# A change to a kernel

A Trainium2 kernel in Tile. Each change is traced through the code before it is run; then its result is given, and at the end why.

## The inputs

From the reference program:

~~~python
kernel_name = 'mk_seq_postln_d1_jaxref_r4_360aa1'
_drawn_inputs = setup_inputs
def setup_inputs(seed: int=0):
    np.random.seed(seed)
    _w = jnp.asarray
    def _L0_attn_setup():
        import math
        import jax, jax.numpy as jnp
        import numpy as np
        EPS_SUM = 1e-07
        EPS_NORM = 1e-12
        def _l2norm(x, axis):
            n = jnp.sqrt(jnp.sum(x * x, axis=axis, keepdims=True))
            return x / jnp.maximum(n, EPS_NORM)
        key = jax.random.key(seed)
        ks = jax.random.split(key, 5)
        b, N, C = (4, 1024, 256)
        x = jax.random.normal(ks[0], (b, N, C), dtype=jnp.float32)
        Wqkv = jax.random.normal(ks[1], (C, 3 * C), dtype=jnp.float32) / math.sqrt(C)
        bqkv = jax.random.normal(ks[2], (3 * C,), dtype=jnp.float32) * 0.01
        Wln = jax.random.normal(ks[3], (C, C), dtype=jnp.float32) / math.sqrt(C)
        bln = jax.random.normal(ks[4], (C,), dtype=jnp.float32) * 0.01
        return {'x': x, 'Wqkv': Wqkv, 'bqkv': bqkv, 'Wln': Wln, 'bln': bln}
    _L0_attn_in = _L0_attn_setup()
    def _L0_ffn_setup():
        import jax, jax.numpy as jnp
        import numpy as np
        B, S, D = (4, 1024, 256)
        E, H = (16, 128)
        key = jax.random.key(seed)
        k0, k1, k2, k3 = jax.random.split(key, 4)
        std = 1.0 / np.sqrt(D)
        input_tensor = jax.random.normal(k0, (B, S, D), dtype=jnp.float32)
        expert_sel = jax.random.normal(k1, (E, D), dtype=jnp.float32) * std
        keys = jax.random.normal(k2, (E, D, H), dtype=jnp.float32) * std
        values = jax.random.normal(k3, (E, H, D), dtype=jnp.float32) * (1.0 / np.sqrt(E * H))
        return {'input_tensor': input_tensor, 'expert_sel': expert_sel, 'keys': keys, 'values': values}
    _L0_ffn_in = _L0_ffn_setup()
    _d = {'L0_attn_x': _L0_attn_in['x'], 'L0_attn_Wqkv': _L0_attn_in['Wqkv'], 'L0_attn_bqkv': _L0_attn_in['bqkv'], 'L0_attn_Wln': _L0_attn_in['Wln'], 'L0_attn_bln': _L0_attn_in['bln'], 'L0_ffn_expert_sel': _L0_ffn_in['expert_sel'], 'L0_ffn_keys': _L0_ffn_in['keys'], 'L0_ffn_values': _L0_ffn_in['values']}
    _x0 = _d['L0_attn_x']
    _d['L0_attn_x'] = jax.random.normal(jax.random.fold_in(jax.random.key(seed), 1), (8, 1024, 256), dtype=_x0.dtype)
    del _x0
    return _d
def setup_inputs(seed=0):
    import zlib
    import numpy as np
    out = dict(_drawn_inputs(seed))
    spreads = {}
    factors = {'L0_attn_bln': 8.0}
    for name, (base, spread) in spreads.items():
        noise = np.random.default_rng([zlib.crc32(name.encode()), seed]).standard_normal(out[name].shape)
        drawn = base * np.exp(spread * noise) if base else spread * noise
        out[name] = jnp.asarray(drawn.astype(out[name].dtype))
    for name, factor in factors.items():
        out[name] = (out[name] * factor).astype(out[name].dtype)
    return out
~~~

## The kernel

This version passes the check below. Lines that stand in the diff are not repeated here, as marked.

~~~python
import math
from contextlib import ExitStack
import concourse.bass as bass
import concourse.tile as tile
from concourse import bass_isa, mybir
from concourse._compat import with_exitstack
F32 = mybir.dt.float32
FR = mybir.dt.float32r
AF = mybir.ActivationFunctionType
ALU = mybir.AluOpType
AX = mybir.AxisListType
ADD = bass_isa.ReduceOp.add
P = 128
D = 256
CH = 512
NE = 16
EPS_SUM = 1e-7
EPS_LN = 1e-5
LAG = 2
def f(ap):
    return ap.bitcast(F32)
@with_exitstack
def attn_ffn_kernel(ctx, tc, x, xT, wqkv, wvT, wln, bcols, bqkv, selT, keys, values, outT):
    nc = tc.nc
    NTOK = x.shape[0]
    NCHK = NTOK // CH
    SEQ = 1024
    PER_B = SEQ // CH
    const = ctx.enter_context(tc.tile_pool(name="const", bufs=1))
    sb = ctx.enter_context(tc.tile_pool(name="sb", bufs=1))
    ps = ctx.enter_context(tc.tile_pool(name="ps", bufs=1, space=bass.MemoryType.PSUM))
    dram = ctx.enter_context(tc.tile_pool(name="dram", bufs=2, space=bass.MemoryType.DRAM))
    nc.scalar.preload_act_table_set("natural_log_exp_and_others")
    def cst(val, nm):
        t = const.tile([P, 1], F32, tag=nm, name=nm)
        nc.vector.memset(t, val)
        return t
# ... lines 38 to 98 stand in the diff
        m = sb.tile([P, 4], F32, tag="tiny", name="cm", bufs=8)
        nc.vector.tensor_reduce(m[:, :n], src, AX.X, ALU.add)
        nc.vector.tensor_scalar(m[:, :n], m[:, :n], -1.0 / D, None, ALU.mult)
        for k in range(n):
# ... lines 103 to 110 stand in the diff
    nc.vector.tensor_reduce(bm, brow[:, :, :D], AX.X, ALU.add)
# ... lines 112 to 179 stand in the diff
                i = 0
                for k in range(2):
# ... lines 182 to 189 stand in the diff
            )
            for j in range(2):
                tt = 2 * g + j
                nc.scalar.activation(
                    k2[:, tt, :], k2[:, tt, :], AF.Square, bias=c_zero, accum_out=s[:, tt : tt + 1]
                )
            sg = s[:, 2 * g : 2 * g + 2]
            nc.vector.tensor_scalar(sg, sg, EPS_SUM, None, ALU.add)
            nc.vector.reciprocal(sg, sg)
            for j in range(2):
                tt = 2 * g + j
                nc.vector.tensor_scalar(k2[:, tt, :], k2[:, tt, :], s[:, tt : tt + 1], None, ALU.mult)
            nc.scalar.copy(kh[:, 2 * g : 2 * g + 2, :], kk)
# ... lines 203 to 213 stand in the diff
            if first:
                nc.gpsimd.tensor_tensor(acc[:, i, :], src[:, 0, :], src[:, 1, :], ALU.add)
# ... lines 216 to 221 stand in the diff
            i = 0
            for tt in range(4):
                dcol = slice(dt * P, (dt + 1) * P)
                for w, r in passes3(nh[c][:, tt, dcol], nl[c][:, tt, dcol], kh[:, tt, :], kl[:, tt, :]):
                    mm(pa[:, dt * D : (dt + 1) * D], w, r, i == 0, i == 11)
                    i += 1
# ... lines 228 to 258 stand in the diff
        nc.vector.tensor_scalar(kn, cs[:, 2:4], 1e-24, None, ALU.max)
        nc.scalar.activation(ky, kn, AF.Ln, bias=c_zero, scale=2.0**40)
        nc.scalar.activation(ky, ky, AF.Exp, bias=c_20ln2, scale=-0.5)
        nc.vector.scalar_tensor_tensor(ka, kn, -0.5, ky, ALU.mult, ALU.mult)
        nc.vector.tensor_tensor(ka, ka, ky, ALU.mult)
        nc.vector.scalar_tensor_tensor(ky, ka, 1.5, ky, ALU.add, ALU.mult)
        nc.vector.tensor_scalar(ky, ky, 1.0 / math.sqrt(SEQ), None, ALU.mult)
        pm = att_ps()
        h = sb.tile([P, 2, D], FR, tag="mh", name=f"mh{b}", bufs=1)
        l = sb.tile([P, 2, D], FR, tag="ml", name=f"ml{b}", bufs=1)
        mt = tmp2(f"mt{b}")
        for ct in range(2):
            cols = slice(ct * P, (ct + 1) * P)
            o = slice(ct * D, (ct + 1) * D)
            i = 0
            for k in range(2):
                for w, r in passes3(ah[:, k, cols], al[:, k, cols], wvlh[:, k, :], wvll[:, k, :]):
                    mm(pm[:, o], w, r, i == 0, i == 5)
                    i += 1
        for ct in range(2):
            o = slice(ct * D, (ct + 1) * D)
            nc.vector.scalar_tensor_tensor(
                mt[:, o], bvlbc, cs[:, ct : ct + 1], pm[:, o], ALU.mult, ALU.add
            )
            nc.vector.tensor_scalar(mt[:, o], mt[:, o], ky[:, ct : ct + 1], None, ALU.mult)
        mv = mt.rearrange("p (k c) -> p k c", k=2)
        nc.scalar.copy(h, mv)
# ... lines 286 to 297 stand in the diff
            ops = []
            for k in range(2):
                ops += passes3(wyh[:, k, cols], wyl[:, k, cols], xh[c][:, k, :], xl[c][:, k, :])
            for k in range(2):
# ... lines 302 to 377 stand in the diff
        mm(pb[:, :D], bvrep[:, k, :], wlc[:, k, :], k == 0, k == 1)
    bvlbc = const.tile([P, D], F32, tag="bvlbc", name="bvlbc")
    nc.vector.tensor_copy(bvlbc, pb[:, :D])
    for jt in range(2):
        for k in range(2):
            mm(
                pb[:, D + jt : D + jt + 1], wlc[:, k, jt * P : (jt + 1) * P],
                bc[:, 4 + k : 5 + k], k == 0, k == 1,
            )
    by = const.tile([P, 2], F32, tag="by", name="by")
    bls = const.tile([P, 1], F32, tag="bls", name="bls")
    blt = const.tile([P, 1], F32, tag="blt", name="blt")
    nc.vector.tensor_tensor(bls, bc[:, 6:7], bc[:, 7:8], ALU.add)
# ... lines 391 to 404 stand in the diff
    vwl = const.tile([P, NE, D], FR, tag="vwl", name="vwl")
    def load_expert_weights(g):
        es = slice(4 * g, 4 * g + 4)
# ... lines 408 to 425 stand in the diff
        sel = sb.tile([P, 1, CH], F32, tag="selb", name=f"selb{c}_{e}", bufs=4)
        nc.sync.dma_start(out=sel, in_=selt[c][e : e + 1, :].partition_broadcast(P))
        hp = ps.tile([P, CH], F32, tag="h", name=f"h{c}_{e}", bufs=3)
        i = 0
        for k in range(2):
            for w, r in passes3(kwh[:, e, k, :], kwl[:, e, k, :], ych[c][:, k, :], ycl[c][:, k, :]):
                mm(hp, w, r, i == 0, i == 5)
                i += 1
        nc.vector.scalar_tensor_tensor(hp, hp, 0.0, sel[:, 0, :], ALU.max, ALU.mult)
        a = sb.tile([P, CH], FR, tag="sh", name=f"sh{c}_{e}", bufs=2)
        b = sb.tile([P, CH], FR, tag="sl", name=f"sl{c}_{e}", bufs=2)
        nc.scalar.copy(a, hp)
        nc.vector.tensor_tensor(b, hp, f(a), ALU.subtract)
        sh[c, e], sl[c, e] = a, b
    def ffn2(c, e):
        if e == 0:
            wps[c] = [ps.tile([P, CH], F32, tag=f"w{v}", name=f"w{v}_{c}", bufs=1) for v in range(2)]
        a, b = sh.pop((c, e)), sl.pop((c, e))
        for v in range(2):
            cols = slice(v * P, (v + 1) * P)
            for i, (w, r) in enumerate(passes3(vwh[:, e, cols], vwl[:, e, cols], a, b)):
# ... lines 447 to 480 stand in the diff
        if i < len(work):
            c, e = work[i]
            if e == 0:
                if units is not None:
                    for _ in units:
# ... lines 486 to 497 stand in the diff
    from concourse.bass_utils import run_bass_kernel_spmd
    g = {k[3:]: np.asarray(v) for k, v in inputs.items()}
    x = g["attn_x"]
    B, N, C = x.shape
    arrays = {
        "x": np.ascontiguousarray(x.reshape(B * N, C)),
        "xT": np.ascontiguousarray(x.reshape(B * N, C).T),
        "wqkv": np.ascontiguousarray(g["attn_Wqkv"]),
        "wvT": np.ascontiguousarray(g["attn_Wqkv"][:, 2 * C :].T),
        "wln": np.ascontiguousarray(g["attn_Wln"]),
        "bcols": np.ascontiguousarray(
            np.concatenate([g["attn_bqkv"], g["attn_bln"]]).reshape(8, P).T
        ),
        "bqkv": np.ascontiguousarray(g["attn_bqkv"]),
        "selT": np.ascontiguousarray(g["ffn_expert_sel"].T),
        "keys": np.ascontiguousarray(g["ffn_keys"]),
        "values": np.ascontiguousarray(g["ffn_values"]),
    }
    nc = bacc.Bacc("TRN2", target_bir_lowering=False, num_devices=1)
    args = [nc.dram_tensor(k, a.shape, mybir.dt.from_np(a.dtype), kind="ExternalInput").ap() for k, a in arrays.items()]
    o = nc.dram_tensor("outT", (C, B * N), F32, kind="ExternalOutput").ap()
    with tile.TileContext(nc, schedule_with_timeline_sim=True) as tc:
        attn_ffn_kernel(tc, *args, o)
    r = run_bass_kernel_spmd(nc, [arrays], core_ids=[0])
    return np.ascontiguousarray(r.results[0]["outT"].T).reshape(B, N, C)
~~~

## The check

Each version is built for the chip and then run in the instruction-level simulator with its race detector on. The run must end, and the outputs must be finite and agree with the reference within bounds. A version can fail by a data race, a semaphore race, a deadlock, NaN or inf, wrong values, a read of memory that it has not written, or a refusal by the build. The simulator fills memory that was never written with NaN and refuses most reads of bytes that still belong to an earlier tile. Tile gives a tile its slot at its first write; tiles of one tag take their slots in the order in which the code first writes them, while other ready work may be reordered; a deadlock over slots is found when the kernel is built.

## Change 1, to the kernel above

~~~diff
--- before.py
+++ after.py
@@ -38,61 +38,67 @@
     c_zero = cst(0.0, "c_zero")
     c_eps = cst(EPS_SUM, "c_eps")
     c_20ln2 = cst(20.0 * math.log(2.0), "c_20ln2")
-    def att_ps():
-        return ps.tile([P, CH], F32, tag="att", name="att", bufs=3)
+    def att_ps(tag="att"):
+        return ps.tile([P, CH], F32, tag=tag, name=tag + "_t", bufs=1 if tag[0] == "w" else 3)
     def tmp4(nm):
-        return sb.tile([P, 2, CH], F32, tag="t4", name=nm, bufs=4)
+        return sb.tile([P, 2, CH], F32, tag="t4", name=nm, bufs=6)
     def tmp2(nm):
-        return sb.tile([P, CH], F32, tag="t2", name=nm, bufs=4)
+        return sb.tile([P, CH], F32, tag="t2", name=nm, bufs=3)
     def mm(out, lhsT, rhs, start, stop):
         nc.tensor.matmul(out, lhsT, rhs, start=start, stop=stop)
     def passes3(ah, al, bh, bl):
         return [(ah, bh), (ah, bl), (al, bh)]
-    def colsum(sq, nm):
-        pre = tmp2(nm + "_pre")
-        nc.gpsimd.tensor_tensor(pre, sq[:, 0, :], sq[:, 1, :], ALU.add)
-        tot = tmp2(nm + "_tot")
-        nc.gpsimd.partition_all_reduce(tot, pre, P, ADD)
-        return tot
+    def colsum(sq, scr, fast, tag="att"):
+        if fast:
+            t = att_ps(tag)
+            for k in range(2):
+                mm(t, ones, sq[:, k, :], k == 0, k == 1)
+            return t
+        nc.gpsimd.tensor_tensor(scr[:, 0, :], sq[:, 0, :], sq[:, 1, :], ALU.add)
+        nc.gpsimd.partition_all_reduce(scr[:, 1, :], scr[:, 0, :], P, ADD)
+        return scr[:, 1, :]
     def rsqrt_newton(v, y, n):
         a = tmp2("rs_a")
         nc.vector.scalar_tensor_tensor(a[:n], v, -0.5, y, ALU.mult, ALU.mult)
         nc.vector.tensor_tensor(a[:n], a[:n], y, ALU.mult)
         nc.vector.scalar_tensor_tensor(y, a[:n], 1.5, y, ALU.add, ALU.mult)
-    xh, xl, nh, nl = {}, {}, {}, {}
-    def load(c):
-        xf = sb.tile([P, 2, CH], F32, tag="ld4", name=f"xf{c}", bufs=2)
+    xf, xh, xl, nf, nh, nl = {}, {}, {}, {}, {}, {}
+    def fetch(c):
+        t = sb.tile([P, 2, CH], F32, tag="ld4", name=f"xf{c}", bufs=2)
         nc.sync.dma_start(
-            out=xf, in_=xT.rearrange("(k p) n -> p k n", p=P)[:, :, c * CH : (c + 1) * CH]
+            out=t, in_=xT.rearrange("(k p) n -> p k n", p=P)[:, :, c * CH : (c + 1) * CH]
         )
-        h = sb.tile([P, 2, CH], FR, tag="xh", name=f"xh{c}", bufs=3)
-        l = sb.tile([P, 2, CH], FR, tag="xl", name=f"xl{c}", bufs=3)
-        nc.scalar.copy(h, xf)
-        nc.gpsimd.tensor_tensor(l, xf, f(h), ALU.subtract)
+        xf[c] = t
+    def split_x(c, eng):
+        t = xf.pop(c)
+        h = sb.tile([P, 2, CH], FR, tag="xh", name=f"xh{c}", bufs=2)
+        l = sb.tile([P, 2, CH], FR, tag="xl", name=f"xl{c}", bufs=2)
+        nc.scalar.copy(h, t)
+        eng.tensor_tensor(l, t, f(h), ALU.subtract)
         xh[c], xl[c] = h, l
-    def load_nat(c):
-        xf = sb.tile([P, 4, D], F32, tag="ld4", name=f"nf{c}", bufs=2)
+    def fetch_nat(c):
+        t = sb.tile([P, 4, D], F32, tag="ld4", name=f"nf{c}", bufs=2)
         nc.sync.dma_start(
-            out=xf, in_=x[c * CH : (c + 1) * CH, :].rearrange("(t p) d -> p t d", p=P)
+            out=t, in_=x[c * CH : (c + 1) * CH, :].rearrange("(t p) d -> p t d", p=P)
         )
-        h = sb.tile([P, 4, D], FR, tag="nh", name=f"nh{c}", bufs=1)
-        l = sb.tile([P, 4, D], FR, tag="nl", name=f"nl{c}", bufs=1)
-        nc.scalar.copy(h, xf)
-        nc.gpsimd.tensor_tensor(l, xf, f(h), ALU.subtract)
+        nf[c] = t
+    def split_nat(c, eng, tags=("nh", "nl"), bufs=1):
+        t = nf.pop(c)
+        h = sb.tile([P, 4, D], FR, tag=tags[0], name=f"nh{c}", bufs=bufs)
+        l = sb.tile([P, 4, D], FR, tag=tags[1], name=f"nl{c}", bufs=bufs)
+        nc.scalar.copy(h, t)
+        eng.tensor_tensor(l, t, f(h), ALU.subtract)
         nh[c], nl[c] = h, l
-    load(0)
-    bc = const.tile([P, 8], F32, tag="bc", name="bc")
-    nc.sync.dma_start(out=bc, in_=bcols)
-    def stage(src):
-        t = sb.tile([P, 2, CH], F32, tag="ld4", name="stg", bufs=2)
+    def stage(src, nm):
+        t = tmp4(nm)
         v = t[:, :, :D]
         nc.sync.dma_start(out=v, in_=src)
         return v
-    def split(src, nm, shape, heng=None, leng=None):
+    def split(src, nm, shape):
         h = const.tile(shape, FR, tag=nm + "h", name=nm + "h")
         l = const.tile(shape, FR, tag=nm + "l", name=nm + "l")
         nc.scalar.copy(h, src)
-        (leng or nc.vector).tensor_tensor(l, src, f(h), ALU.subtract)
+        nc.vector.tensor_tensor(l, src, f(h), ALU.subtract)
         return h, l
     def center_rows(dst, src):
         n = src.shape[1]
@@ -103,8 +109,22 @@
             nc.vector.tensor_scalar(dst[:, k, :], src[:, k, :], m[:, k : k + 1], None, ALU.add)
     def wpart(i):
         return wqkv.rearrange("(k p) n -> p k n", p=P)[:, :, i * D : (i + 1) * D]
-    brow = sb.tile([P, 2, CH], F32, tag="ld4", name="brow", bufs=2)
+    sk_ = stage(wpart(1), "sk")
+    fetch(0)
+    brow = tmp4("brow")
     nc.sync.dma_start(out=brow[:, :, :D], in_=bqkv[: 2 * D].rearrange("(k n) -> k n", k=2).partition_broadcast(P))
+    bc = const.tile([P, 8], F32, tag="bc", name="bc")
+    nc.sync.dma_start(out=bc, in_=bcols)
+    sq_ = stage(wpart(0), "sq")
+    fetch_nat(0)
+    sl_ = stage(wln.rearrange("(k p) n -> p k n", p=P), "sl")
+    svT = stage(wvT.rearrange("(k p) n -> p k n", p=P), "svT")
+    fetch(1)
+    ones = const.tile([P, P], F32, tag="ones", name="ones")
+    nc.gpsimd.memset(ones, 1.0)
+    center_rows(sk_, sk_)
+    wkh, wkl = split(sk_, "wk", [P, 2, D])
+    split_x(0, nc.vector)
     bkbc = const.tile([P, 1, D], F32, tag="bkbc", name="bkbc")
     bq = const.tile([P, 2], F32, tag="bq", name="bq")
     bm = const.tile([P, 2], F32, tag="bm", name="bm")
@@ -112,68 +132,55 @@
     nc.vector.tensor_scalar(bm, bm, -1.0 / D, None, ALU.mult)
     nc.vector.tensor_scalar(bq, bc[:, 0:2], bm[:, 0:1], None, ALU.add)
     nc.vector.tensor_scalar(bkbc[:, 0, :], brow[:, 1, :D], bm[:, 1:2], None, ALU.add)
-    sq_ = stage(wpart(0))
-    center_rows(sq_, sq_)
-    wqh, wql = split(sq_, "wq", [P, 2, D])
-    sk_ = stage(wpart(1))
-    center_rows(sk_, sk_)
-    wkh, wkl = split(sk_, "wk", [P, 2, D])
     q2h, q2l = {}, {}
     ych, ycl, v1s = {}, {}, {}
     selt = {}
     accs, asb, mh, ml = {}, {}, {}, {}
-    def gen_q(c):
+    def gen_q(c, fast=False, tag="att"):
         pq = []
+        qs = tmp4(f"qs{c}")
+        scr = tmp4(f"qscr{c}")
         for ct in range(2):
-            t = att_ps()
+            t = att_ps(tag)
             cols = slice(ct * P, (ct + 1) * P)
-            i = 0
+            ops = []
             for k in range(2):
-                for w, r in passes3(wqh[:, k, cols], wql[:, k, cols], xh[c][:, k, :], xl[c][:, k, :]):
-                    mm(t, w, r, i == 0, i == 5)
-                    i += 1
-                    if i == 4 and ct == 0:
-                        yield
-            pq.append(t)
-            if ct == 0:
-                qs = tmp4("qs")
+                ops += passes3(wqh[:, k, cols], wql[:, k, cols], xh[c][:, k, :], xl[c][:, k, :])
+            for i, (w, r) in enumerate(ops):
+                mm(t, w, r, i == 0, i == 5)
             nc.scalar.activation(qs[:, ct, :], t, AF.Square, bias=bq[:, ct : ct + 1])
-            if ct == 0:
-                yield
-        tot = colsum(qs, "qt")
-        r = tmp2("qr")
+            yield
+        tot = colsum(qs, scr, fast, tag)
+        r, e = scr[:, 0, :], scr[:, 1, :]
         nc.scalar.activation(r, tot, AF.Ln, bias=c_eps)
         nc.scalar.activation(r, r, AF.Exp, bias=c_zero, scale=-1.0)
-        nc.vector.scalar_tensor_tensor(tot, tot, EPS_SUM, r, ALU.add, ALU.mult)
-        nc.vector.scalar_tensor_tensor(r, tot, 2.0, r, ALU.subtract, ALU.mult, reverse0=True)
-        rb = r[:, None, :].to_broadcast([P, 2, CH])
-        nc.vector.tensor_tensor(qs, qs, rb, ALU.mult)
-        s2 = tmp4("s2")
-        nc.scalar.activation(s2, qs, AF.Square, bias=c_zero)
-        m = colsum(s2, "qn")
-        nc.vector.tensor_scalar(m, m, 1e-24, None, ALU.max)
-        y = tmp2("qy")
+        nc.vector.scalar_tensor_tensor(e, tot, EPS_SUM, r, ALU.add, ALU.mult)
+        nc.vector.scalar_tensor_tensor(r, e, 2.0, r, ALU.subtract, ALU.mult, reverse0=True)
+        nc.vector.tensor_tensor(qs, qs, scr[:, 0:1, :].to_broadcast([P, 2, CH]), ALU.mult)
+        nc.scalar.activation(scr, qs, AF.Square, bias=c_zero)
+        tot = colsum(scr, scr, fast, tag)
+        m, y = scr[:, 1, :], scr[:, 0, :]
+        nc.vector.tensor_scalar(m, tot, 1e-24, None, ALU.max)
         nc.scalar.activation(y, m, AF.Ln, bias=c_zero, scale=2.0**40)
         nc.scalar.activation(y, y, AF.Exp, bias=c_20ln2, scale=-0.5)
         rsqrt_newton(m, y, P)
-        yb = y[:, None, :].to_broadcast([P, 2, CH])
-        nc.vector.tensor_tensor(qs, qs, yb, ALU.mult)
+        nc.vector.tensor_tensor(qs, qs, scr[:, 0:1, :].to_broadcast([P, 2, CH]), ALU.mult)
         h = sb.tile([P, 2, CH], FR, tag="q2h", name=f"q2h{c}", bufs=1)
         l = sb.tile([P, 2, CH], FR, tag="q2l", name=f"q2l{c}", bufs=1)
         nc.scalar.copy(h, qs)
-        nc.gpsimd.tensor_tensor(l, qs, f(h), ALU.subtract)
+        (nc.vector if fast else nc.gpsimd).tensor_tensor(l, qs, f(h), ALU.subtract)
         q2h[c], q2l[c] = h, l
-        yield
-    def gen_p(c):
+    k2s, k2h, k2l = {}, {}, {}
+    def gen_k(c, tags=("k2h", "k2l"), bufs=1, ptags=("att", "att")):
         b = c // PER_B
         first = c % PER_B == 0
-        load_nat(c)
-        k2 = sb.tile([P, 4, D], F32, tag="t4", name=f"k2_{c}", bufs=4)
-        kh = sb.tile([P, 4, D], FR, tag="k2h", name=f"k2h{c}", bufs=1)
-        kl = sb.tile([P, 4, D], FR, tag="k2l", name=f"k2l{c}", bufs=1)
+        k2 = sb.tile([P, 4, D], F32, tag="t4", name=f"k2_{c}", bufs=6)
+        kh = sb.tile([P, 4, D], FR, tag=tags[0], name=f"k2h{c}", bufs=bufs)
+        kl = sb.tile([P, 4, D], FR, tag=tags[1], name=f"k2l{c}", bufs=bufs)
+        k2h[c], k2l[c] = kh, kl
         s = sb.tile([P, 4], F32, tag="tiny", name=f"ks{c}", bufs=8)
         for g in range(2):
-            t = att_ps()
+            t = att_ps(ptags[g])
             for j in range(2):
                 tt = 2 * g + j
                 tk = slice(tt * P, (tt + 1) * P)
@@ -182,8 +189,6 @@
                     for w, r in passes3(xh[c][:, k, tk], xl[c][:, k, tk], wkh[:, k, :], wkl[:, k, :]):
                         mm(t[:, j * D : (j + 1) * D], w, r, i == 0, i == 5)
                         i += 1
-                if j == 0:
-                    yield
             kk = k2[:, 2 * g : 2 * g + 2, :]
             nc.vector.tensor_tensor(
                 kk, t.rearrange("p (j d) -> p j d", j=2), bkbc.to_broadcast([P, 2, D]), ALU.add
@@ -203,11 +208,12 @@
             nc.vector.tensor_tensor(
                 kl[:, 2 * g : 2 * g + 2, :], kk, f(kh[:, 2 * g : 2 * g + 2, :]), ALU.subtract
             )
-            yield
+            if g == 0:
+                yield
         if first:
             accs[b] = sb.tile([P, 2, D], F32, tag="acc", name=f"acc{b}", bufs=1)
         acc = accs[b]
-        ksq = sb.tile([P, 4, D], F32, tag="t4", name=f"ksq{c}", bufs=4)
+        ksq = sb.tile([P, 4, D], F32, tag="t4", name=f"ksq{c}", bufs=6)
         nc.scalar.activation(ksq, k2, AF.Square, bias=c_zero)
         for i, src in enumerate((k2, ksq)):
             nc.gpsimd.tensor_tensor(src[:, 0:2, :], src[:, 0:2, :], src[:, 2:4, :], ALU.add)
@@ -216,6 +222,10 @@
             else:
                 nc.gpsimd.tensor_tensor(src[:, 0, :], src[:, 0, :], src[:, 1, :], ALU.add)
                 nc.gpsimd.tensor_tensor(acc[:, i, :], acc[:, i, :], src[:, 0, :], ALU.add)
+        yield
+    def gen_a(c):
+        b = c // PER_B
+        kh, kl = k2h.pop(c), k2l.pop(c)
         pa = att_ps()
         n = 0
         for dt in range(2):
@@ -228,31 +238,34 @@
                     n += 1
                     if n % 8 == 0 and n < 24:
                         yield
-        if first:
+        if c % PER_B == 0:
             a = sb.tile([P, CH], F32, tag="asb", name=f"asb{b}", bufs=1)
             nc.scalar.copy(a, pa)
             asb[b] = a
         else:
-            a = asb[b]
-            nc.vector.tensor_tensor(a, pa, a, ALU.add)
+            nc.vector.tensor_tensor(asb[b], pa, asb[b], ALU.add)
         yield
-        if not first:
-            yield from gen_m(b)
-    def gen_m(b):
+    def gen_m(b, fast=False):
         a = asb[b]
         ah = sb.tile([P, 2, D], FR, tag="k2h", name=f"ah{b}", bufs=1)
         al = sb.tile([P, 2, D], FR, tag="k2l", name=f"al{b}", bufs=1)
         av = a.rearrange("p (k c) -> p k c", k=2)
         nc.scalar.copy(ah, av)
         nc.vector.tensor_tensor(al, av, f(ah), ALU.subtract)
-        red = sb.tile([P, 2 * D], F32, tag="t2", name=f"red{b}", bufs=4)
-        nc.gpsimd.partition_all_reduce(red, accs[b].rearrange("p i c -> p (i c)"), P, ADD)
-        scr = dram.tile([1, 2 * D], F32, tag="scr", name=f"scr{b}")
-        nc.sync.dma_start(out=scr, in_=red[0:1, :])
         cs = sb.tile([P, 4], F32, tag="tiny", name=f"cs{b}", bufs=8)
-        nc.sync.dma_start(
-            out=cs, in_=scr.rearrange("o (i p) -> (o p) i", p=P), allow_slow_non_contiguous=True
-        )
+        if fast:
+            t = att_ps()
+            for i in range(4):
+                mm(t[:, i : i + 1], accs[b][:, i // 2, (i % 2) * P : (i % 2 + 1) * P], ones[:, 0:1], True, True)
+            nc.vector.tensor_copy(cs, t[:, 0:4])
+        else:
+            red = tmp2(f"red{b}")
+            nc.gpsimd.partition_all_reduce(red, accs[b].rearrange("p i c -> p (i c)"), P, ADD)
+            scr = dram.tile([1, 2 * D], F32, tag="scr", name=f"scr{b}")
+            nc.sync.dma_start(out=scr, in_=red[0:1, :])
+            nc.sync.dma_start(
+                out=cs, in_=scr.rearrange("o (i p) -> (o p) i", p=P), allow_slow_non_contiguous=True
+            )
         kn = sb.tile([P, 2], F32, tag="kn", name=f"kn{b}", bufs=2)
         ky = sb.tile([P, 2], F32, tag="ky", name=f"ky{b}", bufs=2)
         ka = sb.tile([P, 2], F32, tag="ka", name=f"ka{b}", bufs=2)
@@ -286,12 +299,11 @@
         nc.vector.tensor_tensor(l, mv, f(h), ALU.subtract)
         mh[b], ml[b] = h, l
         yield
-    def gen_y(c):
+    def gen_y(c, fast=False):
         b = c // PER_B
-        yf = tmp4(f"yf{c}")
         h = sb.tile([P, 2, CH], FR, tag="ych", name=f"ych{c}", bufs=2)
         l = sb.tile([P, 2, CH], FR, tag="ycl", name=f"ycl{c}", bufs=2)
-        s2 = tmp4(f"ys{c}")
+        scr = tmp4(f"yscr{c}")
         for jt in range(2):
             cols = slice(jt * P, (jt + 1) * P)
             t = att_ps()
@@ -302,76 +314,70 @@
                 ops += passes3(mh[b][:, k, cols], ml[b][:, k, cols], q2h[c][:, k, :], q2l[c][:, k, :])
             for i, (w, r) in enumerate(ops):
                 mm(t, w, r, i == 0, i == 11)
-                if i % 4 == 3 and i < 11:
+                if i == 5:
                     yield
-            nc.scalar.activation(yf[:, jt, :], t, AF.Identity, bias=by[:, jt : jt + 1])
-            nc.scalar.copy(h[:, jt, :], yf[:, jt, :])
-            nc.gpsimd.tensor_tensor(l[:, jt, :], yf[:, jt, :], f(h[:, jt, :]), ALU.subtract)
-            nc.scalar.activation(s2[:, jt, :], yf[:, jt, :], AF.Square, bias=c_zero)
+            bj = by[:, jt : jt + 1]
+            nc.scalar.activation(h[:, jt, :], t, AF.Identity, bias=bj)
+            nc.scalar.activation(scr[:, jt, :], t, AF.Square, bias=bj)
+            nc.vector.scalar_tensor_tensor(l[:, jt, :], t, bj, f(h[:, jt, :]), ALU.add, ALU.subtract)
             yield
         ych[c], ycl[c] = h, l
         v1 = sb.tile([P, CH], F32, tag="v1", name=f"v1_{c}", bufs=2)
-        pre = tmp2("y_pre")
-        nc.gpsimd.tensor_tensor(pre, s2[:, 0, :], s2[:, 1, :], ALU.add)
-        nc.gpsimd.partition_all_reduce(v1, pre, P, ADD)
-        nc.vector.tensor_scalar(v1, v1, 1.0 / D, EPS_LN, ALU.mult, ALU.add)
+        tot = colsum(scr, scr, fast)
+        nc.vector.tensor_scalar(v1, tot, 1.0 / D, EPS_LN, ALU.mult, ALU.add)
         v1s[c] = v1
+        n = NE
+        a, z = scr[:n, 0, :], scr[:n, 1, :]
+        nc.scalar.activation(a, v1[:n], AF.Ln, bias=c_zero[:n])
+        nc.scalar.activation(a, a, AF.Exp, bias=c_zero[:n], scale=-0.5)
+        rsqrt_newton(v1[:n], a, n)
         yield
-        n = NE
-        rs = tmp2("rs1")
-        nc.scalar.activation(rs[:n], v1[:n], AF.Ln, bias=c_zero[:n])
-        nc.scalar.activation(rs[:n], rs[:n], AF.Exp, bias=c_zero[:n], scale=-0.5)
-        rsqrt_newton(v1[:n], rs[:n], n)
         t = att_ps()
         ops = []
         for k in range(2):
             ops += [(ew[:, k, :], h[:, k, :]), (ew[:, k, :], l[:, k, :])]
         for i, (w, r) in enumerate(ops):
             mm(t, w, r, i == 0, i == 3)
-        z = tmp2("z")
-        nc.scalar.copy(z[:n], t[32 : 32 + n, :])
-        nc.vector.tensor_tensor(z[:n], t[:n, :], z[:n], ALU.add)
-        nc.vector.tensor_tensor(z[:n], z[:n], rs[:n], ALU.mult)
-        nc.scalar.activation(z[:n], z[:n], AF.Exp, bias=c_zero[:n], scale=-1.0)
-        nc.vector.tensor_scalar(z[:n], z[:n], 2.0**62, 1.0, ALU.min, ALU.add)
-        g = tmp2("g")
-        nc.scalar.activation(g[:n], z[:n], AF.Ln, bias=c_zero[:n])
-        nc.scalar.activation(g[:n], g[:n], AF.Exp, bias=c_zero[:n], scale=-1.0)
-        nc.vector.tensor_tensor(z[:n], z[:n], g[:n], ALU.mult)
-        nc.vector.scalar_tensor_tensor(g[:n], z[:n], 2.0, g[:n], ALU.subtract, ALU.mult, reverse0=True)
+        nc.scalar.copy(z, t[32 : 32 + n, :])
+        nc.vector.tensor_tensor(z, t[:n, :], z, ALU.add)
+        nc.vector.tensor_tensor(z, z, a, ALU.mult)
+        nc.scalar.activation(z, z, AF.Exp, bias=c_zero[:n], scale=-1.0)
+        nc.vector.tensor_scalar(z, z, 2.0**62, 1.0, ALU.min, ALU.add)
+        nc.scalar.activation(a, z, AF.Ln, bias=c_zero[:n])
+        nc.scalar.activation(a, a, AF.Exp, bias=c_zero[:n], scale=-1.0)
+        nc.vector.tensor_tensor(z, z, a, ALU.mult)
+        nc.vector.scalar_tensor_tensor(a, z, 2.0, a, ALU.subtract, ALU.mult, reverse0=True)
         sd = dram.tile([NE, CH], F32, tag="sel", name=f"sel{c}")
-        nc.sync.dma_start(out=sd, in_=g[:n])
+        nc.sync.dma_start(out=sd, in_=a)
         selt[c] = sd
         yield
     def run(*gens):
         for g in gens:
             for _ in g:
                 pass
-    run(gen_q(0))
-    sl_ = stage(wln.rearrange("(k p) n -> p k n", p=P))
-    wlc = sb.tile([P, 2, D], F32, tag="t4", name="wlc", bufs=4)
+    run(gen_k(0))
+    split_x(1, nc.vector)
+    fetch_nat(1)
+    run(gen_k(1, ("ych", "ycl"), 2, ("w0", "w1")))
+    split_nat(0, nc.gpsimd)
+    center_rows(sq_, sq_)
+    wqh, wql = split(sq_, "wq", [P, 2, D])
+    qgen = gen_q(0, True, "h")
+    next(qgen)
+    next(qgen)
+    run(gen_a(0))
+    split_nat(1, nc.gpsimd, ("ych", "ycl"), 2)
+    wlc = tmp4("wlc")[:, :, :D]
     center_rows(wlc, sl_)
-    svT = stage(wvT.rearrange("(k p) n -> p k n", p=P))
     pw = att_ps()
     for dt in range(2):
         for k in range(2):
             mm(pw[:, dt * D : (dt + 1) * D], svT[:, k, dt * P : (dt + 1) * P], wlc[:, k, :], k == 0, k == 1)
-    wvl = sb.tile([P, 2, D], F32, tag="t4", name="wvl", bufs=4)
+    wvl = sb.tile([P, 2, D], F32, tag="selb", name="wvl", bufs=4)
     nc.vector.tensor_copy(wvl, pw.rearrange("p (k d) -> p k d", k=2))
     wvlh, wvll = split(wvl, "wvl", [P, 2, D])
-    wy = sb.tile([P, 2, D], F32, tag="t4", name="wy", bufs=4)
-    nc.vector.tensor_scalar(wy, wvl, -1.0 / D, None, ALU.add)
-    one = sb.tile([P, P], F32, tag="t2", name="one", bufs=4)
-    nc.gpsimd.memset(one, 1.0)
-    nc.gpsimd.affine_select(
-        out=one, in_=one, pattern=[[-1, P]], compare_op=ALU.is_equal, fill=0.0, base=0, channel_multiplier=1
-    )
-    for k in range(2):
-        cols = slice(k * P, (k + 1) * P)
-        nc.vector.tensor_tensor(wy[:, k, cols], wy[:, k, cols], one, ALU.add)
-    wyh, wyl = split(wy, "wy", [P, 2, D])
     pb = att_ps()
-    bvrep = sb.tile([P, 2, P], F32, tag="t2", name="bvrep", bufs=4)
+    bvrep = sb.tile([P, 2, P], F32, tag="selb", name="bvrep", bufs=4)
     for k in range(2):
         nc.vector.tensor_copy(bvrep[:, k, :], bc[:, 4 + k : 5 + k].to_broadcast([P, P]))
     for k in range(2):
@@ -391,14 +397,23 @@
     nc.gpsimd.partition_all_reduce(blt, bls, P, ADD)
     nc.vector.tensor_scalar(blt, blt, -1.0 / D, None, ALU.mult)
     nc.vector.scalar_tensor_tensor(by, pb[:, D : D + 2], blt, bc[:, 6:8], ALU.add, ALU.add)
+    run(gen_a(1), gen_m(0, True), qgen)
+    wy = sb.tile([P, 2, D], F32, tag="selb", name="wy", bufs=4)
+    nc.vector.tensor_scalar(wy, wvl, -1.0 / D, None, ALU.add)
+    one = sb.tile([P, P], F32, tag="selb", name="one", bufs=4)
+    nc.gpsimd.affine_select(
+        out=one, in_=ones, pattern=[[-1, P]], compare_op=ALU.is_equal, fill=0.0, base=0, channel_multiplier=1
+    )
+    for k in range(2):
+        cols = slice(k * P, (k + 1) * P)
+        nc.vector.tensor_tensor(wy[:, k, cols], wy[:, k, cols], one, ALU.add)
+    wyh, wyl = split(wy, "wy", [P, 2, D])
     ef = const.tile([P, 2, NE], F32, tag="ef", name="ef")
     nc.sync.dma_start(out=ef, in_=selT.rearrange("(k p) e -> p k e", p=P))
     ew = const.tile([P, 2, P], FR, tag="ew", name="ew")
     nc.vector.memset(f(ew), 0.0)
     nc.scalar.copy(ew[:, :, 0:NE], ef)
     nc.vector.tensor_tensor(ew[:, :, 32 : 32 + NE], ef, f(ew[:, :, 0:NE]), ALU.subtract)
-    load(1)
-    run(gen_p(0), gen_p(1))
     kwh = const.tile([P, NE, 2, P], FR, tag="kwh", name="kwh")
     kwl = const.tile([P, NE, 2, P], FR, tag="kwl", name="kwl")
     vwh = const.tile([P, NE, D], FR, tag="vwh", name="vwh")
@@ -408,18 +423,25 @@
         t = sb.tile([P, 4, 2, P], F32, tag="ld4", name=f"kst{g}", bufs=2)
         nc.sync.dma_start(out=t, in_=keys[es].rearrange("e (k p) h -> p e k h", p=P))
         nc.scalar.copy(kwh[:, es], t)
-        nc.vector.tensor_tensor(kwl[:, es], t, f(kwh[:, es]), ALU.subtract)
+        nc.gpsimd.tensor_tensor(kwl[:, es], t, f(kwh[:, es]), ALU.subtract)
         u = sb.tile([P, 4, D], F32, tag="ld4", name=f"vst{g}", bufs=2)
         nc.sync.dma_start(out=u, in_=values[es].rearrange("e h v -> h e v"))
-        center_rows(u, u)
-        nc.scalar.copy(vwh[:, es], u)
-        nc.vector.tensor_tensor(vwl[:, es], u, f(vwh[:, es]), ALU.subtract)
-    load_expert_weights(0)
-    run(gen_y(0))
-    for g in range(1, 4):
+        m = sb.tile([P, 4], F32, tag="tiny", name=f"vm{g}", bufs=8)
+        nc.vector.tensor_reduce(m, u, AX.X, ALU.add)
+        nc.vector.tensor_scalar(m, m, -1.0 / D, None, ALU.mult)
+        for i in range(4):
+            e, mi = 4 * g + i, m[:, i : i + 1]
+            nc.scalar.activation(vwh[:, e], u[:, i], AF.Identity, bias=mi)
+            nc.vector.scalar_tensor_tensor(vwl[:, e], u[:, i], mi, f(vwh[:, e]), ALU.add, ALU.subtract)
+    run(gen_y(0, True))
+    for g in range(4):
         load_expert_weights(g)
-    load(2)
-    run(gen_q(1), gen_p(2))
+    run(gen_q(1))
+    fetch(2)
+    split_x(2, nc.gpsimd)
+    fetch_nat(2)
+    split_nat(2, nc.gpsimd)
+    run(gen_k(2), gen_a(2))
     sh, sl = {}, {}
     wps = {}
     def ffn1(c, e):
@@ -447,34 +469,46 @@
                 mm(wps[c][v], w, r, e == 0 and i == 0, e == NE - 1 and i == 2)
     def finish(c):
         w = tmp4(f"w{c}")
-        s2 = tmp4(f"ws{c}")
+        scr = tmp4(f"ws{c}")
+        last = c == NCHK - 1
+        v1 = v1s.pop(c)
+        nc.vector.tensor_scalar(v1, v1, EPS_LN, None, ALU.mult)
         for v in range(2):
             nc.vector.tensor_tensor(w[:, v, :], wps[c][v], f(ych[c][:, v, :]), ALU.add)
         for v in range(2):
-            nc.gpsimd.tensor_tensor(w[:, v, :], w[:, v, :], f(ycl[c][:, v, :]), ALU.add)
-            nc.scalar.activation(s2[:, v, :], w[:, v, :], AF.Square, bias=c_zero)
-        tot = colsum(s2, "wt")
-        v1 = v1s.pop(c)
-        nc.vector.tensor_scalar(v1, v1, EPS_LN, None, ALU.mult)
-        nc.vector.scalar_tensor_tensor(tot, tot, 1.0 / D, v1, ALU.mult, ALU.add)
-        y = tmp2("wy")
-        nc.scalar.activation(y, tot, AF.Ln, bias=c_zero)
+            (nc.vector if last else nc.gpsimd).tensor_tensor(w[:, v, :], w[:, v, :], f(ycl[c][:, v, :]), ALU.add)
+            nc.scalar.activation(scr[:, v, :], w[:, v, :], AF.Square, bias=c_zero)
+        tot = colsum(scr, scr, last)
+        den, y = scr[:, 1, :], scr[:, 0, :]
+        nc.vector.scalar_tensor_tensor(den, tot, 1.0 / D, v1, ALU.mult, ALU.add)
+        nc.scalar.activation(y, den, AF.Ln, bias=c_zero)
         nc.scalar.activation(y, y, AF.Exp, bias=c_zero, scale=-0.5)
-        rsqrt_newton(tot, y, P)
-        yb = y[:, None, :].to_broadcast([P, 2, CH])
-        nc.vector.tensor_tensor(w, w, yb, ALU.mult)
+        rsqrt_newton(den, y, P)
+        nc.vector.tensor_tensor(w, w, scr[:, 0:1, :].to_broadcast([P, 2, CH]), ALU.mult)
         nc.sync.dma_start(
             out=outT.rearrange("(k p) n -> p k n", p=P)[:, :, c * CH : (c + 1) * CH], in_=w
         )
     def att_units(c):
+        if c + 3 < NCHK:
+            fetch(c + 3)
         if c + 1 < NCHK:
-            if c + 3 < NCHK:
-                load(c + 3)
-            yield from gen_y(c + 1)
+            yg = gen_y(c + 1)
+            for _ in range(4):
+                yield next(yg)
+        if c + 3 < NCHK:
+            split_x(c + 3, nc.gpsimd)
+            fetch_nat(c + 3)
         if c + 2 < NCHK:
             yield from gen_q(c + 2)
+        if c + 1 < NCHK:
+            next(yg)
+            yield from yg
         if c + 3 < NCHK:
-            yield from gen_p(c + 3)
+            split_nat(c + 3, nc.gpsimd)
+            yield from gen_k(c + 3)
+            yield from gen_a(c + 3)
+            if (c + 3) % PER_B == PER_B - 1:
+                yield from gen_m((c + 3) // PER_B)
     work = [(c, e) for c in range(NCHK) for e in range(NE)]
     units = None
     for i in range(len(work) + LAG):
@@ -486,12 +520,13 @@
                         pass
                 units = att_units(c)
             ffn1(c, e)
-            next(units, None)
         if i >= LAG:
             c2, e2 = work[i - LAG]
             ffn2(c2, e2)
             if e2 == NE - 1:
                 finish(c2)
+        if i < len(work):
+            next(units, None)
 def kernel(**inputs):
     import numpy as np
     import concourse.bacc as bacc
~~~

### Trace

1. The hunks in order.
   - Helpers: `att_ps(tag)` may draw from PSUM tags `att`, `h`, `w0`, `w1`. `t4` goes from 4 to 6 slots and `t2` from 4 to 3. `colsum` gains a matmul path with `ones`. `load` and `load_nat` become `fetch`/`split_x` and `fetch_nat`/`split_nat`. `xh`/`xl` go from 3 to 2 slots. `stage` moves from `ld4` to `t4`.
   - Start: the DMAs are reordered, and `ones` is added.
   - `gen_q`: `scr` replaces the `t2` temporaries.
   - `gen_p` is cut into `gen_k` and `gen_a`. `gen_m` gains a matmul column sum.
   - `gen_y`: no `yf`; `scr` is reused for `a` and `z`.
   - Prologue: `ych`/`ycl`, `selb`, `h`, `w0` and `w1` are borrowed.
   - Expert weights: the centering is fused into an ACT and a DVE operation.
   - `finish`, `att_units` and the main loop: `scr`, a new unit order, and `next(units)` after `ffn2`/`finish`.

2. PSUM banks. Tags `att` 3, `h` 3, `w0` 1 and `w1` 1 make 8 banks, as before. `bufs=1 if tag[0] == "w" else 3` agrees with each tag's own count. The borrowed tiles are [P, CH] F32, 2 KiB, one bank each. `gen_k(1, ..., ("w0", "w1"))` reads both tiles out long before `wps[0]` is written. `gen_q(0, True, "h")` writes two `h` tiles, then two more for the column sums; the first two are freed by their Square reads, so the fourth finds a slot.

3. SBUF space. `t4` adds 2 x 4 KiB, `t2` drops 2 KiB, `xh` and `xl` drop 4 KiB each, and `ones` adds 512 B. The net is 1.5 KiB less, so space cannot newly run out.

4. `t4` in the prologue: can six slots jam? First writes run sk, brow, sq, sl, svT, k2_0, ksq0, k2_1, ksq1, qs0, wlc, qscr0. sk is freed by `split(sk_, "wk", ...)`, which needs only its own DMA, and brow by `bkbc`. With slots taken from the free pool, during chunk 1 the live tiles are sq, sl, svT, k2_1 and ksq1, five of six. After `split(sq_, "wq")` they are sl, svT, qs0, wlc and qscr0, again five. A fixed rotation would put wlc on svT's slot, and svT is released only by matmuls that read wlc; but slots come from a free pool, so that cycle does not arise.

5. `ld4` with 2 slots. xf0 and nf0 fill it; `fetch(1)` waits for `split_x(0, nc.vector)`, whose data came earlier on the same queue. `fetch_nat(1)` waits for `split_x(1)`. After `split_nat(0)` and `split_nat(1)` both slots are free for `kst0` and `vst0`. In `att_units`, `fetch`, `split_x`, `fetch_nat`, `split_nat` never hold more than two.

6. `ych`/`ycl` with 2 slots. kh1/kl1 take one and nh1/nl1 the other, each 1024 elements, the size of [P, 2, CH]. `gen_a(1)` reads both and frees them. `gen_y(0)` follows.
   In the loop, does ych[c+1] come before ych[c-1] is freed? At c=1, e=0 the first unit of `gen_y(2)` stops at `if i == 5`, before any write to `h`. At e=1, `ffn2(0, 15)` and `finish(0)` are traced first, then `next(units, None)` writes ych2. The slot of ych0 has its last reader ahead in code order, because `next` was moved below `finish`.

7. `xh` with 2 slots. xh2 needs xh0 freed: its last reader is `gen_y(0)`, and `fetch(2)`, `split_x(2)` come after `run(gen_y(0, True))` and `run(gen_q(1))`.
   In `att_units(c)`, `split_x(c + 3)` needs xh[c+1] freed. The four `next(yg)` end at: jt 0 i 5, jt 0 end, jt 1 i 5, jt 1 end. All matmuls over xh[c+1] are traced by then. xh[c+2] remains for `gen_q(c + 2)`. The suspicion is closed by `for _ in range(4)`.

8. Generator counts. `gen_y` yields six times: four in the loop, one after `rsqrt_newton`, one at the end. `next(yg)` takes the fifth and `yield from yg` the sixth, so no StopIteration leaks. `gen_q` yields twice, matching the two `next(qgen)`. At c=15 `att_units` is empty and `next(units, None)` returns None.

9. Single-slot tiles. q2h[c+2] is written after the four `gen_y(c + 1)` units that read q2h[c+1]. mh[1] is written at the end of `att_units(0)`, after `gen_y(1)`, and `gen_y(2)` reads it in `att_units(1)`. ah0 takes `k2h` after `gen_a(0)`. acc1 comes in `gen_k(2)`, after `gen_m(0)` read acc0. nh2 follows `gen_a(0)`. Every name is set first: `bvlbc`, `wvlh` and `by` precede `gen_m(0, True)`; `wyh` and `ew` precede `gen_y(0, True)`.

10. `gen_q` aliases. Slow path: `scr[:, 1, :]` is `tot`; `r` is half 0. `e = (tot + EPS_SUM) * r` overwrites `tot` in place, element for element, after the Ln read it. `r = (2 - e) * r` matches the old step. `scr` is then overwritten by Square after `qs` took `r`. The second `colsum(scr, scr, ...)` adds in place into half 0 and reduces into half 1. `m` is half 1 and `y` half 0: disjoint. On the fast path `tot` is PSUM, so each DVE instruction has one PSUM tensor input.

11. `ones` is F32 [P, P], memset before use, and all lhsT/rhs pairs with it are F32. Output[p, n] is the sum over partitions of sq, the value an all-reduce gives in every partition.

12. `gen_m` fast path. Four matmuls with start=True write columns 0 to 3 of one bank. The Trainium skill says on its PSUM page that the first-matmul flag clears bits over the whole bank but leaves data, and each column is one complete group, so no sum is lost. Column i is `accs[b][:, i // 2, (i % 2) * P ...]`, the order that `"o (i p) -> (o p) i"` gave. `cs[:, 0:2]` stays the sums and `cs[:, 2:4]` the squares.

13. `gen_y` values. h = t + by rounded, scr = (t + by)^2, l = (t + by) - h, the same as through `yf`. ACT and DVE both read bank `t`; Tile orders same-bank accesses of two engines. `a` and `z` are rows 0 to 15 of the two halves of `scr`, written after `v1` took `tot`. `a` is reused for Ln(z) only after `z * a`. The DMA to `sd` reads `a` last.

14. `selb` with 4 slots: wvl (2 KiB), bvrep (1 KiB), wy (2 KiB), one (512 B). That is four, each within the 2 KiB of `sel`, and all freed before the sel loads need them. `affine_select` reads `ones` and writes `one`, leaving `ones` whole for later sums.

15. Expert weights. `m` becomes the negative mean. `vwh[:, e]` = u + m rounded, and `vwl[:, e]` = (u + m) - vwh, with e = 4g + i. `kwl` on GpSimd uses SBUF only. The moved GpSimd operations (`split_nat`, `colsum`, `split_x`) also have no PSUM operand, which the Trainium skill forbids for that engine.

16. `finish` and steady slots. `den` overwrites `tot` in half 1 and `y` takes half 0; `v1` was scaled first. At the last chunk `tot` is an `att` tile, which no generator then holds. `t4` peaks at yscr, qs, qscr, w and ws, five of six. `t2` holds at most red or mt together with short `rs_a` tiles, so three suffice.

17. Weighing. No fault is met on any schedule. The riskiest new accesses are the borrowed slots and `xh` with two slots while `gen_y` is suspended; the four `next(yg)` before `split_x(c + 3, ...)` and `next(units, None)` below `finish(c2)` close them. What remains is how tightly the builder places the `t4` tiles in the prologue. The forecast is a pass.

Verdict before the run: it passes the check (chance of passing: 86 in 100).

### Result

The version passed the check.

## Why change 1 passed

A near version deadlocked:

~~~text
DeadlockException: Deadlock detected!
Tile ych2_1260 (needed by I-1296, InstActivation from kernel.py::320) is waiting for a slot of tag 'ych' of pool 'sb' (bufs=2); all of that tag's slots are held by ych0_441, ych1_713.
Tile sh1_2_1335 (needed by I-1337, InstTensorCopy from kernel.py::454) is waiting for a slot of tag 'sh' of pool 'sb' (bufs=2); all of that tag's slots are held by sh1_0_1254, sh1_1_1286.
Tile w0_1_1346 (needed by I-1348, InstMatmult from kernel.py::48) is waiting for a slot of tag 'w0' of pool 'ps' (bufs=1); all of that tag's slots are held by w0_0_767.
[cut]
~~~

From that version to this one (the hunks that bear on the fault; 10 others are left out):

~~~diff
--- before.py
+++ after.py
@@ -516,5 +521,4 @@
                 units = att_units(c)
             ffn1(c, e)
-            next(units, None)
         if i >= LAG:
             c2, e2 = work[i - LAG]
@@ -522,4 +526,6 @@
             if e2 == NE - 1:
                 finish(c2)
+        if i < len(work):
+            next(units, None)
 def kernel(**inputs):
     import numpy as np
~~~

The tightest place is tag `ych`, with two slots. At chunk 1, `ych0` and `ych1` hold them. The last readers of `ych0` are in `finish(0)`, which is called in the iteration of `ffn1(1, 1)`, since `LAG = 2`. `gen_y(2)` stops once at `if i == 5`, so its second unit, in that same iteration, first writes `ych2`.

In the near version `next(units, None)` followed `ffn1(c, e)` directly. The `ych2` write therefore stood before `finish(0)`. The message shows the wait: `ych2_1260` waits at I-1296 while `ych0_441` and `ych1_713` hold the slots. `w0_0_767`, which `finish(0)` also reads, still blocks `w0_1_1346`; `sh1_2_1335` is caught behind. The link by which I-1296 held back the operations of `finish(0)` is not printed, since the message is cut, and is inferred here. The passing version calls `next(units, None)` after `finish(c2)`, so the release is written first.

The kernel before the change also had the early `next`. There `if i % 4 == 3 and i < 11` yielded twice per half, so `ych2` was first written in the third unit, after `finish(0)`.

The rule that tiles of one tag are first written in code order, and that slot deadlocks are found at build, comes from the check's text; it does not by itself order the reads of `finish(0)` behind the `ych2` write.

On a chip. No chip run of this version is shown, and a pass in the simulator leaves that open.

The trace in hindsight. The forecast was right. Step 6 decided it: it placed the first write of `ych2` at e=1 and closed on `next` standing below `finish`, which is what the near version lacked. The doubt left in step 17, how the builder places the `t4` tiles in the prologue, is settled for the build by the pass. Step 4's free-pool claim was an assumption about the builder; the message's list of slots "held by" tiles fits it without proving it.

To carry over. When a generator interleaved with a pipelined loop loses yields or its `next` moves, find the iteration of its first write to each reused tag and check that the old tile's last reader is written earlier.
